# A change to a kernel

A Trainium2 kernel in raw Bass. Each change is traced through the code before it is run; then its result is given, and at the end why.

## The inputs

From the reference program:

~~~python
kernel_name = 'mk_xattn_seq_d2_seqx_r8_39a634'
~~~

The reference program's inputs, by name, type and shape:

~~~text
x: float32 [16, 64, 256]
ctx_2048: float32 [16, 64, 256]
mask_BxS2_bf1: bool [16, 64]
L0_xattn_w_qk: float32 [64, 64]
L0_xattn_w_v: float32 [64, 64]
L0_xattn_b_v: float32 [64]
L0_xattn_w_t: float32 [64, 64]
L0_xattn_b_t: float32 [64]
L1_xattn_ln1_w: float32 [256]
L1_xattn_ln1_b: float32 [256]
L1_xattn_q_w: float32 [256, 256]
L1_xattn_q_b: float32 [256]
L1_xattn_k_w: float32 [256, 256]
L1_xattn_k_b: float32 [256]
L1_xattn_v_w: float32 [256, 256]
L1_xattn_v_b: float32 [256]
L1_xattn_cproj_w: float32 [256, 256]
L1_xattn_cproj_b: float32 [256]
L1_xattn_ln2_w: float32 [256]
L1_xattn_ln2_b: float32 [256]
L1_xattn_fc_w: float32 [256, 1024]
L1_xattn_fc_b: float32 [1024]
L1_xattn_proj_w: float32 [1024, 256]
L1_xattn_proj_b: float32 [256]
~~~

## The kernel

This version passes the check below.

~~~python
from contextlib import ExitStack
import concourse.bass as bass
from concourse import mybir
F32 = mybir.dt.float32
F32R = mybir.dt.float32r
U8 = mybir.dt.uint8
ALU = mybir.AluOpType
ACT = mybir.ActivationFunctionType
AX = mybir.AxisListType
P = 128
BANK = 512
EXP_LN_SET = 6
FLOAT_MIN = -3.4028234663852886e38
LN_EPS = 1e-5
COLSUM_EPS = 1e-7
LN1_W, LN1_B, Q_B, K_B, V_B, LN2_W, LN2_B = range(0, 14, 2)
FC_B = 14
L0_BV, L0_BT = 22, 23
VEC_ROWS = 24
def xattn_two_layers(nc, A, out):
    B, C, D = A["x"].shape
    H = 16
    HD = D // H
    FF = A["L1_xattn_fc_w"].shape[1]
    N = B // 2
    HALVES = 2
    NH = N // HALVES
    TOK = NH * P
    G = D // P
    J = P // (2 * HD)
    HP = G * J
    M = FF // P
    SCALE = float(HD) ** -0.5
    W = 2 * BANK
    WPARTS = 2 * G * FF // W
    with ExitStack() as ctx:
        def sb(name, shape, dt=F32):
            return ctx.enter_context(nc.sbuf_tensor(name, shape, dt))
        def sem(name):
            return ctx.enter_context(nc.semaphore(name))
        wqk = sb("wqk", [P, C])
        wv0 = sb("wv0", [P, C])
        wt0 = sb("wt0", [P, C])
        gram = sb("gram", [P, P])
        wtT = sb("wtT", [P, P])
        wtvT = sb("wtvT", [P, P])
        bv_cols = sb("bv_cols", [P, P])
        wtbv = sb("wtbv", [P, P])
        ident = sb("ident", [P, P])
        ones = sb("ones", [P, P])
        vec0_rows = sb("vec0_rows", [VEC_ROWS - L0_BV, P])
        vec_rows = sb("vec_rows", [L0_BV, P])
        vec = sb("vec", [P, VEC_ROWS])
        parity = sb("parity", [P, 2])
        keys_b = sb("keys_b", [P, G, 2])
        half_power = sb("half_power", [P, 1])
        wq = sb("wq", [P, G, D])
        wk = sb("wk", [P, G, D])
        wv = sb("wv", [P, G, D])
        wc = sb("wc", [P, G, D])
        wstage = sb("wstage", [P, W])
        wfc = [sb("wfc_hi", [P, G, FF], F32R), sb("wfc_lo", [P, G, FF], F32R)]
        wpj = [sb("wpj_hi", [P, M, D], F32R), sb("wpj_lo", [P, M, D], F32R)]
        cproj_b = sb("cproj_b", [P, D])
        proj_b = sb("proj_b", [P, D])
        mask8 = sb("mask8", [P, N, C], U8)
        maskadd = sb("maskadd", [P, N, C])
        rows = sb("rows", [P, N, D])
        ys = sb("ys", [P, N, D])
        ctxT = sb("ctxT", [P, G, TOK])
        keys = sb("keys", [P, G, 2, N * P])
        vals = sb("vals", [P, N, 2, HP, 2 * HD])
        gx = sb("gx", [P, 2, D])
        uext = sb("uext", [P, 2, 2, 3 * C])
        us = sb("us", [P, 2, 2, 2, P])
        att = sb("att", [P, 2, 2, 2, D])
        nmax = sb("nmax", [P, 2, 2, 2])
        rsum = sb("rsum", [P, 2, 2, 2])
        rinv = sb("rinv", [P, 2, 2, 2])
        csln = sb("csln", [P, D])
        csinv = sb("csinv", [P, D])
        mixn = sb("mixn", [P, D])
        rin = sb("rin", [P, 2, D])
        rout = sb("rout", [P, D])
        stats = sb("stats", [P, 6])
        mv = sb("mv", [P, 2, 2])
        vareps = sb("vareps", [P, 1])
        rstd = sb("rstd", [P, 2, 1])
        shift = sb("shift", [P, 2, 1])
        xn = sb("xn", [P, 2, D])
        x1T = sb("x1T", [P, G, TOK])
        queries = sb("queries", [P, G, N * P])
        probs = sb("probs", [P, 2, G * BANK])
        smax = sb("smax", [P, H])
        psums = sb("psums", [P, 2, H])
        pinv = sb("pinv", [P, 2, H])
        prT = sb("prT", [P, HP, P])
        hdT = sb("hdT", [P, G, P])
        hn = sb("hn", [P, 2, D])
        hidf = sb("hidf", [P, G, P])
        hidT = [sb("hidT_hi", [P, G, N * P], F32R), sb("hidT_lo", [P, G, N * P], F32R)]
        act_ff = ys[:, 0:4, :].rearrange("p (k a) d -> p k (a d)", k=2)
        ff = [sb("ff_hi", [P, M, TOK], F32R), sb("ff_lo", [P, M, TOK], F32R)]
        psum = ctx.enter_context(nc.psum_tensor("psum", [P, 8, BANK], F32))
        PROJ0, ENERGY, MIX, WTX, TURN, FILL = 0, 1, 3, 5, 6, 7
        MLP_BANKS = [4, 5, 4, 5]
        SETUP_WT, SETUP_GRAM, SETUP_WTV, SETUP_VEC0, SETUP_WTBV, SETUP_VEC = 6, 5, 3, 4, 4, 6
        PROBST, HEADS = 4, 6
        wt_loaded, wqk_loaded, wv0_loaded = sem("wt_loaded"), sem("wqk_loaded"), sem("wv0_loaded")
        vec0_loaded, vec_loaded = sem("vec0_loaded"), sem("vec_loaded")
        x_loaded = [sem(f"x_loaded{i}") for i in range(3)]
        y_loaded = [sem(f"y_loaded{i}") for i in range(3)]
        w_loaded = {k: sem("w_loaded_" + k) for k in ("k", "v", "q", "c", "part", "cb", "pb", "mask")}
        diag_zeroed, ones_ready, ident_ready, zeros_ready = map(sem, ("diag_zeroed", "ones_ready", "ident_ready",
                                                                      "zeros_ready"))
        vec0_turned, vec0_ready, vec_turned, vec_ready, wt_turned, wt_ready = map(sem, (
            "vec0_turned", "vec0_ready", "vec_turned", "vec_ready", "wt_turned", "wt_ready"))
        bv_ready, gram_made, gram_ready, wtv_made, wtv_ready, wtbv_made, wtbv_ready = map(sem, (
            "bv_ready", "gram_made", "gram_ready", "wtv_made", "wtv_ready", "wtbv_made", "wtbv_ready"))
        mask_ready, parity_ready, keys_b_ready, stored = map(sem, ("mask_ready", "parity_ready", "keys_b_ready",
                                                                   "stored"))
        S = {k: sem(k) for k in (
            "part_hi part_lo ctx_turned ctx_ready keys_made keys_ready values_made values_ready "
            "proj_made proj_ready energy_made energy_max energy_exp rowsum_inv scaled_u mixed wtx_made colsum_ln "
            "colsum_inv mix_normed relu_in relu_out x1_ready x1_stats x1_meanvar x1_vareps x1_rstd x1_normed x1_turned "
            "x1t_ready queries_made queries_ready x1_plus_bias scores_made scores_masked scores_max scores_shifted "
            "probs_exp probs_sum probs_inv probs_ready probs_turned probst_ready heads_made heads_ready attn_made "
            "hidden_ready hid_stats hid_meanvar hid_vareps hid_rstd hid_shift hid_normed hid_turned hidf_ready hid_hi hid_lo "
            "hid_plus_bias fc_made gelu_ready ff_hi ff_lo mlp_made out_ready").split()}
        def wait(eng, name, count):
            if count > 0:
                eng.wait_ge(S[name], count)
        def bank(n):
            return psum[:, n, :]
        def halfbank(n, k):
            return psum[:, n, k * D:(k + 1) * D]
        def col(i):
            return vec[:, i:i + 1]
        def pairs(t, a, b):
            return t[2 * a:2 * b].rearrange("(n e) c m -> (e c) n m", e=2)
        LOADS = [(0, 1), (1, NH), (NH, N)]
        def landed(eng, sems, n):
            for (a, b), s in zip(LOADS, sems):
                if a <= n < b:
                    eng.wait_ge(s, 16)
        scores_ps = psum[:, 0:J, 0:G * P]
        probsT_ps = psum[:, PROBST:PROBST + 2, :].rearrange("p a (b t) -> p (a b) t", t=P)
        AT = N + 1
        STEPS = range(-1, AT + N + 3)
        UNITS = [(kind, h, i) for h in range(HALVES) for kind in ("ctx", "keys", "values") for i in range(2)]
        FILL_E = {0: 1}
        FILL_A = {-1: 0, 1: 3, 2: 5, 4: 6, 6: 7, AT + 1: 10, AT + 2: 11}
        FILL_B = {0: 2, 1: 4, N: 8}
        FILL_C = {N: 9}
        UNITS_BEFORE = [8, 10]
        WARM_UP = 6
        SPLIT = {1: 0, 2: 1, 4: 2, 6: 3}
        MLP = {AT + 6.6: [("fc", 0), ("fc", 1)], AT + 7: [("fc", 2)], AT + 7.3: [("fc", 3)],
               AT + 7.6: [("fc", 4), ("fc", 5)], AT + 8: [("fc", 6)], AT + 8.3: [("fc", 7)], AT + 8.6: [("pj", 0)],
               AT + 9: [("pj", 1)], AT + 10: [("pj", 2)], AT + 10.6: [("pj", 3)]}
        def units(at, t):
            return [UNITS[at[t]]] if t in at else []
        block = ctx.enter_context(nc.Block())
        def load_vec(eng, layer, name, at, done):
            v = A[f"L{layer}_xattn_" + name]
            if layer == 0:
                dst = vec0_rows[at - L0_BV:at - L0_BV + 1, :].rearrange("r (e c) -> r e c", e=2)
                src = v.rearrange("(r o c) -> r o c", r=1, o=1).broadcast_to([1, 2, C])
            else:
                dst, src = vec_rows[at:at + v.shape[0] // P, :], v.rearrange("(r p) -> r p", p=P)
            eng.dma_start(dst, src).then_inc(done, 16)
        def load_twice(eng, name, w, done):
            src = A["L0_xattn_" + name].rearrange("(o c) m -> o c m", o=1).broadcast_to([2, C, C])
            eng.dma_start(w[:], src).then_inc(done, 16)
        def load_weight(eng, name, w, s):
            eng.dma_start(w[:], A["L1_xattn_" + name].rearrange("(g p) n -> p g n", p=P)).then_inc(w_loaded[s], 16)
        def load_pairs(eng, name, dst, sems, i):
            a, b = LOADS[i]
            eng.dma_start(dst[:, a:b, :], pairs(A[name], a, b)).then_inc(sems[i], 16)
        @block.sync
        def _(sp):
            load_twice(sp, "w_t", wt0, wt_loaded)
            load_twice(sp, "w_v", wv0, wv0_loaded)
            load_pairs(sp, "x", rows, x_loaded, 0)
            load_pairs(sp, "x", rows, x_loaded, 1)
            load_weight(sp, "k_w", wk, "k")
            for name, at in (("ln1_w", LN1_W), ("ln1_b", LN1_B), ("q_b", Q_B), ("k_b", K_B), ("v_b", V_B),
                             ("ln2_w", LN2_W), ("ln2_b", LN2_B), ("fc_b", FC_B)):
                load_vec(sp, 1, name, at, vec_loaded)
            load_weight(sp, "v_w", wv, "v")
            load_pairs(sp, "ctx_2048", ys, y_loaded, 2)
            load_pairs(sp, "x", rows, x_loaded, 2)
            load_weight(sp, "q_w", wq, "q")
            load_weight(sp, "cproj_w", wc, "c")
            fc = A["L1_xattn_fc_w"].rearrange("(g p) n -> g p n", p=P)
            pj = A["L1_xattn_proj_w"].rearrange("(a m p) n -> a p m n", p=P, m=W // D)
            for c in range(WPARTS):
                wait(sp, "part_lo", c)
                if c < G:
                    sp.dma_start(wstage[:], fc[c]).then_inc(w_loaded["part"], 16)
                else:
                    sp.dma_start(wstage[:].rearrange("p (m n) -> p m n", n=D), pj[c - G]
                                 ).then_inc(w_loaded["part"], 16)
            for n in range(N):
                wait(sp, "out_ready", n + 1)
                sp.dma_start(pairs(out, n, n + 1), rows[:, n:n + 1, :]).then_inc(stored, 16)
            sp.wait_ge(stored, N * 16)
        @block.gpsimd
        def _(pool):
            pool.memset(ones[:], 1.0).then_inc(ones_ready, 1)
            pool.wait_ge(ones_ready, 1)
            pool.affine_select(out=ident[:], in_=ones[:], compare_op=ALU.is_equal, fill=0.0, base=0,
                               pattern=[[-1, P]], channel_multiplier=1).then_inc(ident_ready, 1)
            load_vec(pool, 0, "b_v", L0_BV, vec0_loaded)
            load_vec(pool, 0, "b_t", L0_BT, vec0_loaded)
            pool.memset(half_power[:], -0.5).then_inc(zeros_ready, 1)
            pool.memset(uext[:], 1.0).then_inc(zeros_ready, 1)
            pool.memset(vals[:], 0.0).then_inc(zeros_ready, 1)
            for e in range(2):
                src = A["mask_BxS2_bf1"].rearrange("(n e) k -> e n k", e=2)[e:e + 1].broadcast_to([C, N, C])
                pool.dma_start(mask8[e * C:(e + 1) * C, :, :], src).then_inc(w_loaded["mask"], 16)
            pool.wait_ge(zeros_ready, 3)
            def inverse_std(name, n):
                wait(pool, name + "_meanvar", n + 1)
                pool.tensor_scalar(vareps[:], mv[:, n % 2, 1:2], LN_EPS, 1.0, ALU.add,
                                   ALU.mult).then_inc(S[name + "_vareps"], 1)
                wait(pool, name + "_vareps", n + 1)
                wait(pool, name + "_normed", n - 1)
                pool.tensor_tensor(rstd[:, n % 2, :], vareps[:], half_power[:], ALU.pow).then_inc(S[name + "_rstd"], 1)
            def residual(n):
                wait(pool, "relu_out", n + 1)
                pool.tensor_tensor(rows[:, n, :], rows[:, n, :], rout[:], ALU.add).then_inc(S["x1_ready"], 1)
            def first_norm(n):
                inverse_std("x1", n)
                if n == 0:
                    pool.wait_ge(w_loaded["cb"], 16)
                    pool.wait_ge(w_loaded["pb"], 16)
                wait(pool, "x1_normed", n + 1)
                pool.tensor_tensor(rows[:, n, :], rows[:, n, :], cproj_b[:], ALU.add).then_inc(S["x1_plus_bias"], 1)
            for t in STEPS:
                if 0 <= t - 2 < N - 1:
                    residual(t - 2)
                n = t
                if 0 <= n < N:
                    for e in range(2):
                        wait(pool, "rowsum_inv", 2 * n + e + 1)
                        wait(pool, "mixed", 2 * (n - 2) + e + 1)
                        for j in range(2):
                            pool.tensor_scalar(us[:, n % 2, e, j, :], uext[:, n % 2, j, e * C:e * C + P],
                                               rinv[:, n % 2, e, j:j + 1], 1.0, ALU.mult,
                                               ALU.mult).then_inc(S["scaled_u"], 1)
                if t == 0:
                    for name, w, s in (("cproj_b", cproj_b, "cb"), ("proj_b", proj_b, "pb")):
                        src = A["L1_xattn_" + name].rearrange("(o d) -> o d", o=1).broadcast_to([P, D])
                        pool.dma_start(w[:], src).then_inc(w_loaded[s], 16)
                if 0 <= t - 2 < N - 1:
                    first_norm(t - 2)
                if t == N:
                    residual(N - 1)
                    first_norm(N - 1)
                if t in SPLIT:
                    c = SPLIT[t]
                    wait(pool, "part_hi", c + 1)
                    hi, lo = (wfc, wpj)[c // G]
                    k = c % G
                    hi, lo = (x[:, k, :] if c < G else x[:, k * (W // D):(k + 1) * (W // D), :] for x in (hi, lo))
                    src = wstage[:] if c < G else wstage[:].rearrange("p (m n) -> p m n", n=D)
                    pool.tensor_tensor(lo, src, hi.bitcast(F32), ALU.subtract).then_inc(S["part_lo"], 1)
                n = t - AT - 2
                if 0 <= n < N:
                    inverse_std("hid", n)
                    wait(pool, "hid_rstd", n + 1)
                    pool.tensor_scalar(shift[:, n % 2, :], mv[:, n % 2, 0:1], rstd[:, n % 2, :], -1.0, ALU.mult,
                                       ALU.mult).then_inc(S["hid_shift"], 1)
                n = t - AT - 3
                if 0 <= n < N:
                    wait(pool, "hid_hi", n + 1)
                    cols = slice(n * P, (n + 1) * P)
                    pool.tensor_tensor(hidT[1][:, :, cols], hidf[:], hidT[0][:, :, cols].bitcast(F32),
                                       ALU.subtract).then_inc(S["hid_lo"], 1)
                n = t - AT + 1
                if 0 <= n < N:
                    wait(pool, "probs_inv", n + 1)
                    heads = probs[:, n % 2, :].rearrange("p (h k) -> p h k", h=H)
                    pool.tensor_tensor(heads, heads, pinv[:, n % 2, :].unsqueeze(2).broadcast_to([P, H, C]),
                                       ALU.mult).then_inc(S["probs_ready"], 1)
                n = t - AT - 2
                if 0 <= n < N:
                    wait(pool, "hid_normed", n + 1)
                    pool.tensor_tensor(rows[:, n, :], rows[:, n, :], proj_b[:], ALU.add).then_inc(S["hid_plus_bias"], 1)
        def gelu(act, h, unit):
            k = M * h + unit[1]
            wait(act, "fc_made", k + 1)
            wait(act, "ff_lo", k - 1)
            act.activation(act_ff[:, k % 2, :], bank(k % 4), ACT.Gelu_apprx_tanh,
                           bias=col(FC_B + unit[1])).then_inc(S["gelu_ready"], 1)
        @block.scalar
        def _(act):
            load_twice(act, "w_qk", wqk, wqk_loaded)
            load_pairs(act, "ctx_2048", ys, y_loaded, 0)
            load_pairs(act, "ctx_2048", ys, y_loaded, 1)
            def identity(dst, src, bias, scale, done):
                act.activation(dst, src, ACT.Identity, bias=bias, scale=scale).then_inc(S[done], 1)
            def fill(unit):
                kind, h, i = unit
                if kind == "ctx":
                    wait(act, "ctx_turned", 2 * h + i + 1)
                    wait(act, "values_made", 2 * h)
                    act.copy(ctxT[:, :, 2 * i * P:2 * (i + 1) * P].rearrange("p g (a t) -> p a g t", a=2),
                             bank(FILL).rearrange("p (a g t) -> p a g t", a=2, g=G)).then_inc(S["ctx_ready"], 1)
                if kind == "keys":
                    wait(act, "keys_made", 2 * h + i + 1)
                    if h == i == 0:
                        act.wait_ge(keys_b_ready, G)
                    for a in range(2):
                        identity(keys[:, i, a, h * TOK:(h + 1) * TOK], bank(FILL), keys_b[:, i, a:a + 1],
                                 parity[:, a:a + 1], "keys_ready")
                if kind == "values":
                    wait(act, "values_made", 2 * h + i + 1)
                    if h == i == 0:
                        act.wait_ge(zeros_ready, 3)
                    n = NH * h + 2 * i
                    for e in range(2):
                        src = psum[e * C:(e + 1) * C, FILL, :].rearrange("p (a i b d) -> p a i b d", a=2, b=2, d=HD)
                        for b in range(2):
                            act.copy(vals[b * C:(b + 1) * C, n:n + 2, e, :, b * HD:(b + 1) * HD],
                                     src[:, :, :, b, :]).then_inc(S["values_ready"], 1)
            def energy_exp(n, e):
                wait(act, "energy_max", 2 * n + e + 1)
                wait(act, "mixed", 2 * (n - 2) + e + 1)
                for j in range(2):
                    act.activation(att[:, n % 2, e, j, :], halfbank(ENERGY + e, j), ACT.Exp,
                                   bias=nmax[:, n % 2, e, j:j + 1],
                                   accum_out=rsum[:, n % 2, e, j:j + 1]).then_inc(S["energy_exp"], 1)
            act.add_instruction(mybir.InstLoadActFuncSet(name=nc.get_next_instruction_name(),
                                                         act_func_set_id=EXP_LN_SET, ins=[], outs=[]))
            def mlp_units(at):
                for u in MLP.get(at, []):
                    if u[0] == "fc":
                        gelu(act, 0, u)
            def relu(n):
                wait(act, "relu_in", n + 1)
                wait(act, "x1_ready", n)
                if n == 0:
                    act.wait_ge(vec0_ready, 1)
                act.activation(rout[:], rin[:, n % 2, :], ACT.Relu, bias=col(L0_BT)).then_inc(S["relu_out"], 1)
            def norm_weight(n):
                wait(act, "x1_turned", n + 1)
                wait(act, "queries_made", G * (n // NH))
                if n == 0:
                    act.wait_ge(vec_ready, 1)
                for g in range(G):
                    identity(x1T[:, g, (n % NH) * P:(n % NH + 1) * P], psum[:, TURN, g * P:(g + 1) * P],
                             col(LN1_B + g), col(LN1_W + g), "x1t_ready")
            def queries_bias(h, g):
                wait(act, "queries_made", G * h + g + 1)
                identity(queries[:, g, h * TOK:(h + 1) * TOK], bank(FILL), col(Q_B + g), 1.0, "queries_ready")
            for t in STEPS:
                for u in units(FILL_E, t):
                    fill(u)
                if 0 <= t < N:
                    energy_exp(t, 0)
                if 0 <= t < N:
                    energy_exp(t, 1)
                if 0 <= t - 2 < N - 1:
                    relu(t - 2)
                for u in units(FILL_A, t):
                    fill(u)
                n = t - 1
                if 0 <= n < N:
                    wait(act, "mixed", 2 * n + 2)
                    for e in range(2):
                        act.activation(csln[e * C:(e + 1) * C, :],
                                       psum[(1 - e) * C:(2 - e) * C, MIX + n % 2, e * D:(e + 1) * D], ACT.Ln,
                                       bias=COLSUM_EPS).then_inc(S["colsum_ln"], 1)
                    wait(act, "colsum_ln", 2 * n + 2)
                    wait(act, "mix_normed", 2 * n)
                    act.activation(csinv[:], csln[:], ACT.Exp, scale=-1.0).then_inc(S["colsum_inv"], 1)
                for u in units(FILL_B, t):
                    fill(u)
                if t == N - 1:
                    queries_bias(0, 0)
                if 0 <= t - 3 < N - 2:
                    norm_weight(t - 3)
                if t == N - 1:
                    queries_bias(0, 1)
                if t == N:
                    relu(N - 1)
                for u in units(FILL_C, t):
                    fill(u)
                if t == N:
                    norm_weight(N - 2)
                if t == AT:
                    norm_weight(N - 1)
                    queries_bias(1, 0)
                n = t - AT - 1
                if 0 <= n < N:
                    wait(act, "heads_made", n + 1)
                    for g in range(G):
                        identity(hdT[:, g, :], psum[:, HEADS, g * P:(g + 1) * P], col(V_B + g), 1.0, "heads_ready")
                mlp_units(t)
                n = t - AT - 3
                if 0 <= n < N:
                    wait(act, "hid_turned", n + 1)
                    wait(act, "hid_lo", n)
                    for g in range(G):
                        identity(hidf[:, g, :], psum[:, FILL, g * P:(g + 1) * P], col(LN2_B + g), col(LN2_W + g),
                                 "hidf_ready")
                n = t - AT + 1
                if 0 <= n < N:
                    wait(act, "scores_shifted", n + 1)
                    act.activation(probs[:, n % 2, :], probs[:, n % 2, :], ACT.Exp,
                                   scale=SCALE).then_inc(S["probs_exp"], 1)
                mlp_units(t + 0.3)
                n = t - AT
                if 0 <= n < N:
                    wait(act, "probs_turned", n + 1)
                    for k in range(2):
                        half = prT[:, k * HP // 2:(k + 1) * HP // 2, :]
                        act.copy(half.rearrange("p a t -> p (a t)"), bank(PROBST + k)).then_inc(S["probst_ready"], 1)
                if t == AT:
                    queries_bias(1, 1)
                n = t - AT - 2
                if 0 <= n < N:
                    wait(act, "hid_shift", n + 1)
                    wait(act, "hid_turned", n - 1)
                    act.activation(hn[:, n % 2, :], rows[:, n, :], ACT.Identity, bias=shift[:, n % 2, :],
                                   scale=rstd[:, n % 2, :]).then_inc(S["hid_normed"], 1)
                mlp_units(t + 0.6)
            for m in range(M):
                gelu(act, 1, ("fc", m))
        @block.vector
        def _(dve):
            for w in (wtT, gram, wtvT):
                ins = dve.memset(w[:], 0.0)
            ins.then_inc(diag_zeroed, 1)
            dve.wait_ge(ident_ready, 1)
            dve.tensor_reduce(parity[:], ident[:].rearrange("p (j a d) -> p a j d", a=2, d=HD), AX.XY,
                              ALU.add).then_inc(parity_ready, 1)
            dve.wait_ge(diag_zeroed, 1)
            def diagonal(dst, b, done):
                for e in range(2):
                    r = slice(e * C, (e + 1) * C)
                    dve.tensor_copy(dst[r, r], psum[r, b, 0:C]).then_inc(done, 1)
            dve.wait_ge(wt_turned, 1)
            diagonal(wtT, SETUP_WT, wt_ready)
            dve.wait_ge(gram_made, 1)
            diagonal(gram, SETUP_GRAM, gram_ready)
            dve.wait_ge(vec0_turned, 1)
            dve.tensor_copy(vec[:, L0_BV:VEC_ROWS], psum[:, SETUP_VEC0, 0:VEC_ROWS - L0_BV]).then_inc(vec0_ready, 1)
            dve.wait_ge(wtv_made, 1)
            diagonal(wtvT, SETUP_WTV, wtv_ready)
            dve.wait_ge(vec0_ready, 1)
            dve.tensor_scalar(bv_cols[:], ones[:], col(L0_BV), None, ALU.mult).then_inc(bv_ready, 1)
            def mean_var(name, n):
                dve.bn_stats(stats[:], rows[:, n, :]).then_inc(S[name + "_stats"], 1)
                wait(dve, name + "_stats", n + 1)
                dve.bn_aggr(mv[:, n % 2, :], stats[:]).then_inc(S[name + "_meanvar"], 1)
            def rowsum_inv(n, e):
                wait(dve, "energy_exp", 2 * (2 * n + e + 1))
                wait(dve, "scaled_u", 4 * (n - 1))
                dve.reciprocal(rinv[:, n % 2, e, :], rsum[:, n % 2, e, :]).then_inc(S["rowsum_inv"], 1)
            def mix_normed(n):
                wait(dve, "colsum_inv", n + 1)
                for e in range(2):
                    dve.tensor_tensor(mixn[e * C:(e + 1) * C, :],
                                      psum[e * C:(e + 1) * C, MIX + n % 2, e * D:(e + 1) * D],
                                      csinv[e * C:(e + 1) * C, :], ALU.mult).then_inc(S["mix_normed"], 1)
            def relu_in(n):
                wait(dve, "mix_normed", 2 * n + 2)
                wait(dve, "wtx_made", n + 1)
                wait(dve, "relu_out", n - 1)
                dve.tensor_tensor(rin[:, n % 2, :], halfbank(WTX, 0), mixn[:],
                                  ALU.subtract).then_inc(S["relu_in"], 1)
            def x1_norm(n):
                wait(dve, "x1_rstd", n + 1)
                wait(dve, "x1_turned", n - 1)
                dve.tensor_scalar(xn[:, n % 2, :], rows[:, n, :], mv[:, n % 2, 0:1], rstd[:, n % 2, :], ALU.subtract,
                                  ALU.mult).then_inc(S["x1_normed"], 1)
            def hidden(n):
                wait(dve, "attn_made", n + 1)
                wait(dve, "x1_plus_bias", n + 1)
                dve.tensor_tensor(rows[:, n, :], halfbank(HEADS, 0), rows[:, n, :],
                                  ALU.add).then_inc(S["hidden_ready"], 1)
            def hidden_mean_var(n):
                wait(dve, "hidden_ready", n + 1)
                mean_var("hid", n)
            def split_ff(h, m):
                k = M * h + m
                wait(dve, "gelu_ready", k + 1)
                wait(dve, "mlp_made", NH * h)
                dve.tensor_copy(ff[0][:, m, :], act_ff[:, k % 2, :]).then_inc(S["ff_hi"], 1)
                wait(dve, "ff_hi", k + 1)
                dve.tensor_tensor(ff[1][:, m, :], act_ff[:, k % 2, :], ff[0][:, m, :].bitcast(F32),
                                  ALU.subtract).then_inc(S["ff_lo"], 1)
            def result(h, i):
                n = NH * h + i
                wait(dve, "mlp_made", n + 1)
                wait(dve, "hid_plus_bias", n + 1)
                dve.tensor_tensor(rows[:, n, :], halfbank(MLP_BANKS[i], 0), rows[:, n, :],
                                  ALU.add).then_inc(S["out_ready"], 1)
            def mlp_unit(h, unit):
                (split_ff if unit[0] == "fc" else result)(h, unit[1])
            for t in STEPS:
                n = t
                if 0 <= n < N:
                    for e in range(2):
                        wait(dve, "energy_made", 2 * n + e + 1)
                        wait(dve, "energy_exp", 2 * (2 * (n - 2) + e + 1))
                        dve.tensor_reduce(nmax[:, n % 2, e, :], bank(ENERGY + e).rearrange("p (j m) -> p j m", j=2),
                                          AX.X, ALU.max, negate=True).then_inc(S["energy_max"], 1)
                n = t + 1
                if 0 <= n < N:
                    wait(dve, "proj_made", n + 1)
                    dve.tensor_copy(gx[:, n % 2, :], halfbank(PROJ0, 0)).then_inc(S["proj_ready"], 1)
                    wait(dve, "scaled_u", 4 * (n - 1))
                    if n == 0:
                        dve.wait_ge(wtbv_made, 1)
                        dve.tensor_copy(wtbv[:], psum[:, SETUP_WTBV, 0:P]).then_inc(wtbv_ready, 1)
                        dve.wait_ge(wtbv_ready, 1)
                        dve.wait_ge(zeros_ready, 3)
                    dst = uext[:, n % 2, :, :].rearrange("p j (b c) -> p j b c", b=3)[:, :, 0:3:2, :]
                    dve.tensor_tensor(dst, halfbank(PROJ0, 1).rearrange("p (j b c) -> p j b c", j=2, b=2),
                                      wtbv[:].rearrange("p (b c) -> p b c", b=2).unsqueeze(1)
                                      .broadcast_to([P, 2, 2, C]), ALU.add).then_inc(S["proj_ready"], 1)
                if 0 <= t < N:
                    rowsum_inv(t, 0)
                if 0 <= t - 2 < N - 1:
                    mix_normed(t - 2)
                if 0 <= t < N:
                    rowsum_inv(t, 1)
                if 0 <= t - 2 < N - 1:
                    relu_in(t - 2)
                if 0 <= t - 3 < N - 2:
                    x1_norm(t - 3)
                if t == 0:
                    dve.wait_ge(vec_turned, 1)
                    dve.tensor_copy(vec[:, 0:L0_BV], psum[:, SETUP_VEC, 0:L0_BV]).then_inc(vec_ready, 1)
                    dve.wait_ge(parity_ready, 1)
                    dve.wait_ge(vec_ready, 1)
                    for g in range(G):
                        dve.tensor_scalar(keys_b[:, g, :], parity[:], col(K_B + g), None,
                                          ALU.mult).then_inc(keys_b_ready, 1)
                n = t - 2
                if 0 <= n < N - 1:
                    wait(dve, "x1_ready", n + 1)
                    mean_var("x1", n)
                if t in SPLIT:
                    c = SPLIT[t]
                    dve.wait_ge(w_loaded["part"], 16 * (c + 1))
                    k = c % G
                    hi = wfc[0][:, k, :] if c < G else wpj[0][:, k * (W // D):(k + 1) * (W // D), :]
                    src = wstage[:] if c < G else wstage[:].rearrange("p (m n) -> p m n", n=D)
                    dve.tensor_copy(hi, src).then_inc(S["part_hi"], 1)
                if t == 5:
                    dve.wait_ge(w_loaded["mask"], 32)
                    dve.tensor_scalar(maskadd[:], mask8[:], -1.0, -FLOAT_MIN, ALU.add,
                                      ALU.mult).then_inc(mask_ready, 1)
                if t == N:
                    x1_norm(N - 2)
                    mix_normed(N - 1)
                    relu_in(N - 1)
                if 0 <= t - AT - 2 < N:
                    hidden(t - AT - 2)
                n = t - AT + 1
                s = n % 2
                if 0 <= n < N:
                    def heads():
                        return probs[:, s, :].rearrange("p (h k) -> p h k", h=H)
                    wait(dve, "scores_made", n + 1)
                    if n == 0:
                        dve.wait_ge(mask_ready, 1)
                    wait(dve, "probs_turned", n - 1)
                    dve.tensor_tensor(probs[:, s, :].rearrange("p (j i k) -> p j i k", j=J, k=C),
                                      scores_ps.rearrange("p j (i k) -> p j i k", k=C),
                                      maskadd[:, n:n + 1, :].unsqueeze(1).broadcast_to([P, J, H // J, C]),
                                      ALU.add).then_inc(S["scores_masked"], 1)
                    wait(dve, "scores_masked", n + 1)
                    dve.tensor_reduce(smax[:], heads(), AX.X, ALU.max).then_inc(S["scores_max"], 1)
                    if t == N:
                        wait(dve, "x1_ready", N)
                        mean_var("x1", N - 1)
                    wait(dve, "scores_max", n + 1)
                    dve.tensor_tensor(heads(), heads(), smax[:].unsqueeze(2).broadcast_to([P, H, C]),
                                      ALU.subtract).then_inc(S["scores_shifted"], 1)
                    if t == N:
                        x1_norm(N - 1)
                if 0 <= t - AT - 2 < N:
                    hidden_mean_var(t - AT - 2)
                for u in MLP.get(t, []):
                    mlp_unit(0, u)
                n = t - AT - 3
                if 0 <= n < N:
                    wait(dve, "hidf_ready", 2 * n + 2)
                    dve.tensor_copy(hidT[0][:, :, n * P:(n + 1) * P], hidf[:]).then_inc(S["hid_hi"], 1)
                n = t - AT + 1
                if 0 <= n < N:
                    wait(dve, "probs_exp", n + 1)
                    dve.tensor_reduce(psums[:, s, :], heads(), AX.X, ALU.add).then_inc(S["probs_sum"], 1)
                    wait(dve, "probs_sum", n + 1)
                    wait(dve, "probs_ready", n - 1)
                    dve.reciprocal(pinv[:, s, :], psums[:, s, :]).then_inc(S["probs_inv"], 1)
                for u in MLP.get(t + 0.3, []) + MLP.get(t + 0.6, []):
                    mlp_unit(0, u)
            for m in range(M):
                mlp_unit(1, ("fc", m))
            for i in range(NH):
                mlp_unit(1, ("pj", i))
        @block.tensor
        def _(pe):
            def mm(dst, lhsT, rhs, start=True, stop=True):
                return pe.matmul(dst, lhsT, rhs, start=start, stop=stop)
            pe.wait_ge(ones_ready, 1)
            for _ in range(WARM_UP):
                mm(psum[:, ENERGY, 0:P], ones[:], ones[:])
            pe.wait_ge(ident_ready, 1)
            pe.wait_ge(wt_loaded, 16)
            for r in (slice(0, C), slice(C, P)):
                ins = mm(psum[r, SETUP_WT, 0:C], wt0[r, :], ident[r, r])
            ins.then_inc(wt_turned, 1)
            pe.wait_ge(wqk_loaded, 16)
            for r in (slice(0, C), slice(C, P)):
                ins = mm(psum[r, SETUP_GRAM, 0:C], wqk[r, :], wqk[r, :])
            ins.then_inc(gram_made, 1)
            pe.wait_ge(vec0_loaded, 2 * 16)
            pe.transpose(psum[:, SETUP_VEC0, 0:VEC_ROWS - L0_BV], vec0_rows[:],
                         ident[0:VEC_ROWS - L0_BV, 0:VEC_ROWS - L0_BV]).then_inc(vec0_turned, 1)
            pe.wait_ge(wv0_loaded, 16)
            pe.wait_ge(wt_ready, 2)
            for r in (slice(0, C), slice(C, P)):
                ins = mm(psum[r, SETUP_WTV, 0:C], wv0[r, :], wtT[r, r])
            ins.then_inc(wtv_made, 1)
            def free_fill(i):
                if i > 0:
                    kind, h, k = UNITS[i - 1]
                    wait(pe, *{"ctx": ("ctx_ready", 2 * h + k + 1), "keys": ("keys_ready", 2 * (2 * h + k + 1)),
                               "values": ("values_ready", 4 * (2 * h + k + 1))}[kind])
            def fill(i):
                kind, h, k = UNITS[i]
                free_fill(i)
                if i in UNITS_BEFORE:
                    wait(pe, "queries_ready", G * (UNITS_BEFORE.index(i) + 1))
                if kind == "ctx":
                    for a in range(2):
                        n = NH * h + 2 * k + a
                        landed(pe, y_loaded, n)
                        for g in range(G):
                            ins = pe.transpose(psum[:, FILL, a * D + g * P:a * D + (g + 1) * P],
                                               ys[:, n, g * P:(g + 1) * P], ident[:])
                    ins.then_inc(S["ctx_turned"], 1)
                if kind == "keys":
                    pe.wait_ge(w_loaded["k"], 16)
                    wait(pe, "ctx_ready", 2 * (h + 1))
                    for c in range(G):
                        ins = mm(bank(FILL), wk[:, c, k * P:(k + 1) * P], ctxT[:, c, :], c == 0, c == G - 1)
                    ins.then_inc(S["keys_made"], 1)
                if kind == "values":
                    pe.wait_ge(w_loaded["v"], 16)
                    for a in range(2):
                        tok = slice((2 * k + a) * P, (2 * k + a + 1) * P)
                        for c in range(G):
                            ins = mm(halfbank(FILL, a), ctxT[:, c, tok], wv[:, c, :], c == 0, c == G - 1)
                    ins.then_inc(S["values_made"], 1)
            def mlp_unit(h, unit):
                kind, i = unit
                if kind == "fc":
                    k = M * h + i
                    if k < 4:
                        wait(pe, "scores_masked", N)
                    wait(pe, "gelu_ready", k - 3)
                    wait(pe, "hid_lo", NH * (h + 1))
                    if k == 0:
                        wait(pe, "part_lo", WPARTS)
                    for c in range(G):
                        for a, b in ((0, 0), (0, 1), (1, 0)):
                            ins = mm(bank(k % 4), wfc[a][:, c, i * P:(i + 1) * P],
                                     hidT[b][:, c, h * TOK:(h + 1) * TOK], c == 0 and a + b == 0,
                                     c == G - 1 and (a, b) == (1, 0))
                    ins.then_inc(S["fc_made"], 1)
                else:
                    b0 = MLP_BANKS[i]
                    wait(pe, "probst_ready", 2 * N)
                    wait(pe, "out_ready", NH * h + i - 1)
                    for m in range(M):
                        if i == 0:
                            wait(pe, "ff_lo", M * h + m + 1)
                        for a, b in ((0, 0), (0, 1), (1, 0)):
                            ins = mm(halfbank(b0, 0), ff[a][:, m, i * P:(i + 1) * P], wpj[b][:, m, :],
                                     m == 0 and a + b == 0, m == M - 1 and (a, b) == (1, 0))
                    ins.then_inc(S["mlp_made"], 1)
            def turn_x1(n):
                wait(pe, "x1_normed", n + 1)
                wait(pe, "x1t_ready", 2 * n)
                for g in range(G):
                    ins = pe.transpose(psum[:, TURN, g * P:(g + 1) * P], xn[:, n % 2, g * P:(g + 1) * P], ident[:])
                ins.then_inc(S["x1_turned"], 1)
            def make_queries(h, g):
                if h == 0:
                    pe.wait_ge(w_loaded["q"], 16)
                if g == 0:
                    free_fill(UNITS_BEFORE[h])
                wait(pe, "queries_ready", G * h + g)
                wait(pe, "x1t_ready", 2 * NH * (h + 1))
                for c in range(G):
                    ins = mm(bank(FILL), wq[:, c, g * P:(g + 1) * P], x1T[:, c, :], c == 0, c == G - 1)
                ins.then_inc(S["queries_made"], 1)
            for t in STEPS:
                n = t
                if 0 <= n < N:
                    for e in range(2):
                        wait(pe, "proj_ready", 2 * n + 1)
                        wait(pe, "energy_exp", 2 * (2 * (n - 1) + e + 1))
                        landed(pe, y_loaded, n)
                        r = slice(e * C, (e + 1) * C)
                        for j in range(2):
                            ins = mm(halfbank(ENERGY + e, j), ys[r, n, j * P:(j + 1) * P], gx[r, n % 2, :])
                        ins.then_inc(S["energy_made"], 1)
                if t in FILL_E:
                    fill(FILL_E[t])
                n = t + 1
                if 0 <= n < N:
                    if n == 0:
                        pe.wait_ge(gram_ready, 2)
                    landed(pe, x_loaded, n)
                    wait(pe, "proj_ready", 2 * n)
                    mm(halfbank(PROJ0, 0), gram[:], rows[:, n, :])
                    if n == 0:
                        pe.wait_ge(wtv_ready, 2)
                    for j in range(2):
                        ins = mm(psum[:, PROJ0, D + j * P:D + (j + 1) * P], rows[:, n, j * P:(j + 1) * P], wtvT[:])
                    ins.then_inc(S["proj_made"], 1)
                    if n == 0:
                        pe.wait_ge(bv_ready, 1)
                        mm(psum[:, SETUP_WTBV, 0:P], bv_cols[:], wtT[:]).then_inc(wtbv_made, 1)
                if t == 0:
                    pe.wait_ge(vec_loaded, 8 * 16)
                    pe.transpose(psum[:, SETUP_VEC, 0:L0_BV], vec_rows[:],
                                 ident[0:L0_BV, 0:L0_BV]).then_inc(vec_turned, 1)
                if t in FILL_A:
                    fill(FILL_A[t])
                n = t - 1
                if 0 <= n < N:
                    for e in range(2):
                        wait(pe, "scaled_u", 2 * (2 * n + e + 1))
                        wait(pe, "mix_normed", 2 * (n - 1))
                        for j in range(2):
                            ins = mm(halfbank(MIX + n % 2, e), us[:, n % 2, e, j, :], att[:, n % 2, e, j, :], j == 0,
                                     j == 1)
                        ins.then_inc(S["mixed"], 1)
                    wait(pe, "relu_in", n)
                    mm(halfbank(WTX, 0), wtT[:], rows[:, n, :]).then_inc(S["wtx_made"], 1)
                if t in FILL_B:
                    fill(FILL_B[t])
                if t == N - 1:
                    make_queries(0, 0)
                if 0 <= t - 3 < N - 2:
                    turn_x1(t - 3)
                if t == N - 1:
                    make_queries(0, 1)
                n = t - AT + 1
                if 0 <= n < N:
                    if n == 0:
                        wait(pe, "energy_exp", 4 * N)
                        wait(pe, "mix_normed", 2 * (N - 1))
                    wait(pe, "queries_ready", G * (n // NH + 1))
                    wait(pe, "keys_ready", 4 * (n // NH + 1))
                    wait(pe, "scores_masked", n)
                    for g in range(G):
                        for e in range(2):
                            k = slice(n * P + e * C, n * P + (e + 1) * C)
                            for j in range(J):
                                r = slice(32 * j, 32 * (j + 1))
                                ins = mm(scores_ps[e * C:(e + 1) * C, j, g * P:(g + 1) * P], queries[r, g, k],
                                         keys[r, g, :, k])
                    ins.then_inc(S["scores_made"], 1)
                if t in FILL_C:
                    fill(FILL_C[t])
                if t == N:
                    turn_x1(N - 2)
                if t == AT:
                    turn_x1(N - 1)
                    make_queries(1, 0)
                n = t - AT - 1
                if 0 <= n < N:
                    wait(pe, "probst_ready", 2 * (n + 1))
                    wait(pe, "values_ready", 4 * (n // 2 + 1))
                    wait(pe, "x1t_ready", 2 * N)
                    wait(pe, "hidden_ready", n)
                    for e in range(2):
                        for g in range(G):
                            for j in range(J):
                                ins = mm(psum[32 * j:32 * (j + 1), HEADS, g * P + e * C:g * P + (e + 1) * C],
                                         vals[:, n, e, g * J + j, :], prT[:, j * G + g, e * C:(e + 1) * C])
                    ins.then_inc(S["heads_made"], 1)
                for u in MLP.get(t, []):
                    mlp_unit(0, u)
                n = t - AT - 3
                if 0 <= n < N:
                    wait(pe, "hid_normed", n + 1)
                    wait(pe, "queries_ready", 2 * G)
                    wait(pe, "values_ready", 4 * 4)
                    wait(pe, "hidf_ready", 2 * n)
                    for g in range(G):
                        ins = pe.transpose(psum[:, FILL, g * P:(g + 1) * P], hn[:, n % 2, g * P:(g + 1) * P], ident[:])
                    ins.then_inc(S["hid_turned"], 1)
                for u in MLP.get(t + 0.3, []):
                    mlp_unit(0, u)
                n = t - AT
                if 0 <= n < N:
                    if n == 0:
                        wait(pe, "relu_in", N)
                    wait(pe, "probs_ready", n + 1)
                    wait(pe, "probst_ready", 2 * n)
                    for i in range(HP):
                        ins = pe.transpose(probsT_ps[:, i, :], probs[:, n % 2, i * P:(i + 1) * P], ident[:])
                    ins.then_inc(S["probs_turned"], 1)
                if t == AT:
                    make_queries(1, 1)
                n = t - AT - 1
                if 0 <= n < N:
                    if n == 0:
                        pe.wait_ge(w_loaded["c"], 16)
                    wait(pe, "heads_ready", 2 * (n + 1))
                    for c in range(G):
                        ins = mm(halfbank(HEADS, 0), hdT[:, c, :], wc[:, c, :], c == 0, c == G - 1)
                    ins.then_inc(S["attn_made"], 1)
                for u in MLP.get(t + 0.6, []):
                    mlp_unit(0, u)
            for m in range(M):
                mlp_unit(1, ("fc", m))
            for i in range(NH):
                mlp_unit(1, ("pj", i))
_OUT = ((16, 64, 256), "float32")
def kernel(**inputs):
    import numpy as _np
    import concourse.bacc as _bacc
    from concourse import mybir as _mybir
    from concourse.bass_utils import run_bass_kernel_spmd as _run
    nc = _bacc.Bacc("TRN2", target_bir_lowering=False, num_devices=1)
    arrays, aps = {}, {}
    for name, a in inputs.items():
        a = _np.ascontiguousarray(a)
        if a.dtype == _np.bool_:
            a = a.view(_np.uint8)
        arrays[f"in_{name}_dram"] = a
        aps[name] = nc.dram_tensor(f"in_{name}_dram", a.shape, _mybir.dt.from_np(a.dtype), kind="ExternalInput").ap()
    out = nc.dram_tensor("out_0_dram", _OUT[0], _mybir.dt.from_np(_np.dtype(_OUT[1])), kind="ExternalOutput").ap()
    xattn_two_layers(nc, aps, out)
    r = _run(nc, [arrays], core_ids=[0])
    return r.results[0]["out_0_dram"]
~~~

## The check

Each version is built for the chip and then run in the instruction-level simulator with its race detector on. The run must end, and the outputs must be finite and agree with the reference within bounds. A version can fail by a data race, a semaphore race, a deadlock, NaN or inf, wrong values, a read of memory that it has not written, or a refusal by the build. The simulator fills memory that was never written with NaN and refuses most reads of bytes that still belong to an earlier tile.

## Change 1, to the kernel above

~~~diff
--- before.py
+++ after.py
@@ -195,7 +195,7 @@
             fc = A["L1_xattn_fc_w"].rearrange("(g p) n -> g p n", p=P)
             pj = A["L1_xattn_proj_w"].rearrange("(a m p) n -> a p m n", p=P, m=W // D)
             for c in range(WPARTS):
-                wait(sp, "part_lo", c)
+                wait(sp, "part_lo", 2 * c)
                 if c < G:
                     sp.dma_start(wstage[:], fc[c]).then_inc(w_loaded["part"], 16)
                 else:
@@ -227,6 +227,16 @@
                 wait(pool, name + "_vareps", n + 1)
                 wait(pool, name + "_normed", n - 1)
                 pool.tensor_tensor(rstd[:, n % 2, :], vareps[:], half_power[:], ALU.pow).then_inc(S[name + "_rstd"], 1)
+            def low_part(c, b):
+                wait(pool, "part_hi", c + 1)
+                hi, lo = (wfc, wpj)[c // G]
+                if c < G:
+                    hi, lo, src = (x[:, b * BANK:(b + 1) * BANK] for x in (hi[:, c, :], lo[:, c, :], wstage))
+                else:
+                    m = (c - G) * (W // D) + b * (BANK // D)
+                    hi, lo = (x[:, m:m + BANK // D, :] for x in (hi, lo))
+                    src = wstage[:, b * BANK:(b + 1) * BANK].rearrange("p (m n) -> p m n", n=D)
+                pool.tensor_tensor(lo, src, hi.bitcast(F32), ALU.subtract).then_inc(S["part_lo"], 1)
             def residual(n):
                 wait(pool, "relu_out", n + 1)
                 pool.tensor_tensor(rows[:, n, :], rows[:, n, :], rout[:], ALU.add).then_inc(S["x1_ready"], 1)
@@ -238,8 +248,6 @@
                 wait(pool, "x1_normed", n + 1)
                 pool.tensor_tensor(rows[:, n, :], rows[:, n, :], cproj_b[:], ALU.add).then_inc(S["x1_plus_bias"], 1)
             for t in STEPS:
-                if 0 <= t - 2 < N - 1:
-                    residual(t - 2)
                 n = t
                 if 0 <= n < N:
                     for e in range(2):
@@ -249,6 +257,10 @@
                             pool.tensor_scalar(us[:, n % 2, e, j, :], uext[:, n % 2, j, e * C:e * C + P],
                                                rinv[:, n % 2, e, j:j + 1], 1.0, ALU.mult,
                                                ALU.mult).then_inc(S["scaled_u"], 1)
+                if t in SPLIT:
+                    low_part(SPLIT[t], 0)
+                if 0 <= t - 2 < N - 1:
+                    residual(t - 2)
                 if t == 0:
                     for name, w, s in (("cproj_b", cproj_b, "cb"), ("proj_b", proj_b, "pb")):
                         src = A["L1_xattn_" + name].rearrange("(o d) -> o d", o=1).broadcast_to([P, D])
@@ -259,13 +271,7 @@
                     residual(N - 1)
                     first_norm(N - 1)
                 if t in SPLIT:
-                    c = SPLIT[t]
-                    wait(pool, "part_hi", c + 1)
-                    hi, lo = (wfc, wpj)[c // G]
-                    k = c % G
-                    hi, lo = (x[:, k, :] if c < G else x[:, k * (W // D):(k + 1) * (W // D), :] for x in (hi, lo))
-                    src = wstage[:] if c < G else wstage[:].rearrange("p (m n) -> p m n", n=D)
-                    pool.tensor_tensor(lo, src, hi.bitcast(F32), ALU.subtract).then_inc(S["part_lo"], 1)
+                    low_part(SPLIT[t], 1)
                 n = t - AT - 2
                 if 0 <= n < N:
                     inverse_std("hid", n)
@@ -670,7 +676,7 @@
                     wait(pe, "gelu_ready", k - 3)
                     wait(pe, "hid_lo", NH * (h + 1))
                     if k == 0:
-                        wait(pe, "part_lo", WPARTS)
+                        wait(pe, "part_lo", 2 * WPARTS)
                     for c in range(G):
                         for a, b in ((0, 0), (0, 1), (1, 0)):
                             ins = mm(bank(k % 4), wfc[a][:, c, i * P:(i + 1) * P],
@@ -688,6 +694,9 @@
                             ins = mm(halfbank(b0, 0), ff[a][:, m, i * P:(i + 1) * P], wpj[b][:, m, :],
                                      m == 0 and a + b == 0, m == M - 1 and (a, b) == (1, 0))
                     ins.then_inc(S["mlp_made"], 1)
+            def wtx(n):
+                wait(pe, "relu_in", n)
+                mm(halfbank(WTX, 0), wtT[:], rows[:, n, :]).then_inc(S["wtx_made"], 1)
             def turn_x1(n):
                 wait(pe, "x1_normed", n + 1)
                 wait(pe, "x1t_ready", 2 * n)
@@ -736,6 +745,8 @@
                     pe.wait_ge(vec_loaded, 8 * 16)
                     pe.transpose(psum[:, SETUP_VEC, 0:L0_BV], vec_rows[:],
                                  ident[0:L0_BV, 0:L0_BV]).then_inc(vec_turned, 1)
+                if 0 <= t - 2 < N - 1:
+                    wtx(t - 2)
                 if t in FILL_A:
                     fill(FILL_A[t])
                 n = t - 1
@@ -747,8 +758,8 @@
                             ins = mm(halfbank(MIX + n % 2, e), us[:, n % 2, e, j, :], att[:, n % 2, e, j, :], j == 0,
                                      j == 1)
                         ins.then_inc(S["mixed"], 1)
-                    wait(pe, "relu_in", n)
-                    mm(halfbank(WTX, 0), wtT[:], rows[:, n, :]).then_inc(S["wtx_made"], 1)
+                if t == N:
+                    wtx(N - 1)
                 if t in FILL_B:
                     fill(FILL_B[t])
                 if t == N - 1:
~~~

### Trace

1. The diff, hunk by hunk.
   - Sync: the wait before the `wstage` load becomes `wait(sp, "part_lo", 2 * c)`.
   - Pool, new helper `low_part(c, b)`: half-width subtractions on `wstage`, `wfc`/`wpj`, with `part_hi` waited and `part_lo` incremented.
   - Pool loop: `residual(t - 2)` (`rows`, `rout`, `x1_ready`) moves from the head of the step to after the `scaled_u` work.
   - Pool loop: `low_part(SPLIT[t], 0)` goes in front of the moved `residual`.
   - Pool loop: the old full-width block becomes `low_part(SPLIT[t], 1)` in its old place.
   - PE: the fc wait becomes `2 * WPARTS`.
   - PE: new helper `wtx(n)` (PSUM bank 5, `wtT`, `rows`, `relu_in`, `wtx_made`).
   - PE: `wtx(t - 2)` is called before `FILL_A`.
   - PE: the old call after `mixed` goes, and `wtx(N - 1)` is called at `t == N`.

2. Constants. The output is (16, 64, 256), so B = 16, C = 64, D = 256. Then N = 8, NH = 4, G = 2, AT = 9, W = 1024. `fc[c]` of shape [P, FF] fills `wstage` of [P, W], so FF = 1024, WPARTS = 4, M = 8. `SPLIT = {1: 0, 2: 1, 4: 2, 6: 3}`.

3. The `part_lo` counts. Each chunk now gives two increments, at b = 0 and b = 1. The load of chunk c needs chunks 0..c-1 finished, which is 2c. The fc wait needs 4 chunks, which is 8 = `2 * WPARTS`. All increments come from Pool. The counts agree.

4. The slices in `low_part`. For c < 2, `hi[:, c, :]` is [P, 1024], cut to columns 0..511 and 512..1023, with the same slice of `wstage`. For c = 2 or 3, m = (c - 2) * 4 + b * 2, and two rows of 256 are taken, against 512 columns of `wstage` viewed as [P, 2, 256]. At c = 3, b = 1, m = 6 and rows 6 and 7 are taken; M = 8, so this is in bounds. All operands are SBUF on Pool, as GpSimd requires. The name `src` in the helper is local. Together the two halves cover every element that fc and pj read.

5. The moved `wtx`. At PE step t it handles n = t - 2 for t = 2..8, n = 0..6; at t = 8 `wtx(7)` follows. The order of n is still 0..7, each once. Can bank 5 be overwritten while DVE reads it? `wait(pe, "relu_in", n)` puts `wtx(n)` after the read by `relu_in(n-1)`. Can `rows[:, n, :]` already hold the residual sum? `residual(n)` waits `relu_out` n+1, which follows `relu_in` n+1, which waits `wtx_made` n+1. Both are closed.

6. Does the later `wtx` block its consumer? DVE `relu_in(n)` is at step n + 2, and PE `wtx(n)` is at step n + 2 after energy(n+2) and proj(n+3). Middle trip n = 2, step 4: energy(4) needs `energy_exp` of unit 3 and `proj_ready` 9, both from step 3. proj(5) needs `proj_ready` 10, again from DVE step 3. DVE before `relu_in(2)` needs energy(4), proj(5), `scaled_u` 16 (Pool step 3) and `colsum_inv` 3 (ACT step 3). These PE and DVE orders alone form no cycle. At step 8, `wtx(7)` needs `relu_in` 7, which is `relu_in(6)` early in DVE step 8; that needs `wtx(6)`, which PE has issued ahead of mixed(7). This closes as well.

7. Now Pool's new order. The question is whether `low_part(SPLIT[t], 0)` waits on something that itself needs `residual(t - 2)`, now placed behind it. The wait is `wait(pool, "part_hi", c + 1)`. The only increment is in the DVE loop: `dve.tensor_copy(hi, src).then_inc(S["part_hi"], 1)` under `if t in SPLIT`. Just before it in the same DVE step stands:
   `n = t - 2`, `if 0 <= n < N - 1:`, `wait(dve, "x1_ready", n + 1)`, `mean_var("x1", n)`.
   `x1_ready` is incremented only in Pool's `residual`.

8. First trip, t = 1, c = 0. On DVE n = -1, so there is no `x1_ready` wait. The chunk 0 load has no `part_lo` wait, DVE copies it, and `part_hi` = 1. Pool passes `low_part(0, 0)`, has no residual at t - 2 = -1, and does `low_part(0, 1)`. `part_lo` = 2, which frees the load of chunk 1. This trip runs.

9. Second trip, t = 2, c = 1. Pool does the `scaled_u` work of n = 2: this needs `rowsum_inv` 6, which DVE gives before `relu_in(0)`. Pool then enters `low_part(1, 0)` and waits for `part_hi` >= 2, with the value at 1. DVE at t = 2 runs `mix_normed(0)`, `rowsum_inv(2, 1)` and `relu_in(0)`, then reaches `wait(dve, "x1_ready", 1)`. That count comes from `residual(0)`, which Pool issues at t = 2 only after `low_part(1, 0)`. DVE cannot reach the copy that brings `part_hi` to 2 until `x1_ready` is 1.

10. Can another path break the ring? `part_hi` has no other incrementer. `x1_ready` comes only from `residual`; the other call, `residual(N - 1)`, is at t = 8 and later on the same queue. Each engine's waits sit in its own instruction stream, so Pool does not pass its wait to get to `residual`, and DVE does not pass its own to get to the copy. In the old order `residual(0)` stood at the head of Pool's step 2, ahead of the `part_hi` wait. So the move makes a true cycle: Pool waits on DVE, DVE waits on Pool.

11. The remaining trips t = 4 and t = 6 have the same shape (`x1_ready` 3 against `part_hi` 3; 5 against 4), but they are never reached. Before step 2, no changed access is unordered: the only half-width writes done are those of chunk 0, and their `wstage` reuse is held by `part_lo` 2.

12. Weighing. The slices, counts and `wtx` move hold under the printed waits. The ring between `wait(pool, "part_hi", 2)` and `wait(dve, "x1_ready", 1)` at t = 2 depends on no timing, so it is met on every schedule. The remaining engines then drain to their own waits and the run should not end. The forecast is a deadlock.

Verdict before the run: it deadlocks (chance of passing: 2 in 100).

### Result

The version deadlocked.

~~~text
DeadlockException: Deadlock detected!
simulate(): machine quiescent with 16 timeline(s) still parked — deadlock:
  Core 0: DVE waits for PL, PL waits for DVE.
  Core 0: DVE is stuck at I-822 (BNStats, kernel.py:462): x1_ready (Sem162) is 0 and must be >= 1. PL I-136 (TensorTensor, kernel.py:242) would add 1, but comes 1 instruction after I-134, where PL is stuck; 7 more instructions would add to it.
  Core 0: PL is stuck at I-134 (Ten
~~~

## Trying a fix

Step 9 names this ring: DVE parks with `x1_ready` at 0 against 1, and PL's I-134 sits 1 instruction before the increment at I-136. The cut-off count is likely `part_hi`. DVE must copy before waiting for `x1_ready`; this preserves Pool's new order and mends every `SPLIT` step.

~~~diff
--- before.py
+++ after.py
@@ -548,8 +548,4 @@
                         dve.tensor_scalar(keys_b[:, g, :], parity[:], col(K_B + g), None,
                                           ALU.mult).then_inc(keys_b_ready, 1)
-                n = t - 2
-                if 0 <= n < N - 1:
-                    wait(dve, "x1_ready", n + 1)
-                    mean_var("x1", n)
                 if t in SPLIT:
                     c = SPLIT[t]
@@ -559,4 +555,8 @@
                     src = wstage[:] if c < G else wstage[:].rearrange("p (m n) -> p m n", n=D)
                     dve.tensor_copy(hi, src).then_inc(S["part_hi"], 1)
+                n = t - 2
+                if 0 <= n < N - 1:
+                    wait(dve, "x1_ready", n + 1)
+                    mean_var("x1", n)
                 if t == 5:
                     dve.wait_ge(w_loaded["mask"], 32)
~~~

The copy now needs only its load, whose `part_lo` count comes from an earlier Pool step: 2, 4 and 6 at steps 2, 4 and 6. Pool can then pass `low_part(c, 0)` and issue `residual`. The new risk is a ring through `first_norm`, but the `x1_norm` that frees it precedes any copy in the next DVE step. Counts are unchanged; a race hidden by the deadlock remains possible, though none is seen. Chance of passing: 92 in 100.

The patched version passed the check.

The pass confirms that the ring is gone; the patched version was not run on a chip. The patch cures the fault and keeps the change. It gives up running `mean_var` ahead of the copy, so it waits for the chunk's load. "DVE must copy" is too strong: by the printed waits, `residual` ahead of `low_part(SPLIT[t], 0)` would also serve, though that order was not run. "needs only its load" is false: `x1_norm(t - 3)`'s `x1_rstd` wait also precedes copies at t = 4 and 6. Naming `part_hi` guessed at the cut-off line.

## Why change 1 failed

The decider is a code rule: each engine meets its own waits in program order. Before the change `residual(t - 2)` stood at the head of Pool's step, so the same DVE order was safe. A chip would hang too: the Trainium skill's PSUM page calls the ScalarE, VectorE and GpSimdE queues strict FIFO, and its page on debugging hangs names unsatisfiable semaphore waits as a cause.

The trace in hindsight. The forecast was right. Step 9 decided it, and step 10 showed that neither semaphore has another incrementer that could come sooner; both hold. Recounted: `part_lo` reaches 8 over four chunks, `scaled_u` 16 is complete after Pool step 3, and the later pairs are `x1_ready` 3 with `part_hi` 3 at t = 4, and 5 with 4 at t = 6. The message's 7 further adders match the eight `residual` calls less one. The patched version keeps the slices, the counts and the `wtx` move that steps 3 to 6 closed, and its pass fits those closures.

To carry over. When an instruction is moved behind a wait on one engine, find the engine that meets that wait, and check whether, ahead of the increment in its own stream, it waits for the moved instruction, directly or through other engines.
